# A change to a kernel

A Trainium2 kernel in raw Bass. Each change is traced through the code before it is run; then its result is given, and at the end why.

## The inputs

From the reference program:

~~~python
kernel_name = 'mk_macaron_d1_jaxref_r4_b288b8'
_drawn_inputs = setup_inputs
def setup_inputs(seed: int=0):
    np.random.seed(seed)
    _w = jnp.asarray
    def _L0_attn_setup():
        import jax, jax.numpy as jnp
        import numpy as np
        HIDDEN = 256
        HEADS = 16
        HEAD_DIM = HIDDEN // HEADS
        ROPE_BASE = 10000.0
        def _rope_cos_sin(seq_len, dim):
            inv_freq = 1.0 / ROPE_BASE ** (jnp.arange(0, dim, 2, dtype=jnp.float32) / dim)
            t = jnp.arange(seq_len, dtype=jnp.float32)
            freqs = jnp.einsum('i,j->ij', t, inv_freq)
            emb = jnp.concatenate([freqs, freqs], axis=-1)
            return (jnp.cos(emb), jnp.sin(emb))
        def _apply_rope(x, cos, sin):
            x1, x2 = (x[..., 0::2], x[..., 1::2])
            c = cos[..., :x1.shape[-1]]
            s = sin[..., :x1.shape[-1]]
            return jnp.concatenate([x1 * c - x2 * s, x1 * s + x2 * c], axis=-1)
        key = jax.random.key(seed)
        ks = jax.random.split(key, 9)
        B, S = (4, 512)
        lim = 1.0 / np.sqrt(HIDDEN)
        def lin(kw, kb):
            W = jax.random.uniform(kw, (HIDDEN, HIDDEN), jnp.float32, -lim, lim)
            b = jax.random.uniform(kb, (HIDDEN,), jnp.float32, -lim, lim)
            return (W, b)
        Wq, bq = lin(ks[0], ks[1])
        Wk, bk = lin(ks[2], ks[3])
        Wv, bv = lin(ks[4], ks[5])
        Wo, bo = lin(ks[6], ks[7])
        x = jax.random.normal(ks[8], (B, S, HIDDEN), jnp.float32)
        return {'x': x, 'Wq': Wq, 'bq': bq, 'Wk': Wk, 'bk': bk, 'Wv': Wv, 'bv': bv, 'Wo': Wo, 'bo': bo}
    _L0_attn_in = _L0_attn_setup()
    def _L0_ffn_setup():
        import jax, jax.numpy as jnp
        import numpy as np
        B, T, D, E, TOP_K = (4, 1024, 256, 8, 2)
        CAPACITY_FACTOR = 1.5
        key = jax.random.key(seed)
        k1, k2, k3 = jax.random.split(key, 3)
        x = jax.random.normal(k1, (B, T, D), dtype=jnp.float32)
        Wr = jax.random.normal(k2, (E, D), dtype=jnp.float32) * 0.02
        We = jax.random.normal(k3, (E, D, D), dtype=jnp.float32) * 0.02
        return {'x': x, 'Wr': Wr, 'We': We}
    _L0_ffn_in = _L0_ffn_setup()
    _d = {'L0_attn_x': _L0_attn_in['x'], 'L0_attn_Wq': _L0_attn_in['Wq'], 'L0_attn_bq': _L0_attn_in['bq'], 'L0_attn_Wk': _L0_attn_in['Wk'], 'L0_attn_bk': _L0_attn_in['bk'], 'L0_attn_Wv': _L0_attn_in['Wv'], 'L0_attn_bv': _L0_attn_in['bv'], 'L0_attn_Wo': _L0_attn_in['Wo'], 'L0_attn_bo': _L0_attn_in['bo'], 'L0_ffn_Wr': _L0_ffn_in['Wr'], 'L0_ffn_We': _L0_ffn_in['We']}
    _x0 = _d['L0_attn_x']
    _d['L0_attn_x'] = jax.random.normal(jax.random.fold_in(jax.random.key(seed), 1), (2, 4096, 256), dtype=_x0.dtype)
    del _x0
    return _d
def setup_inputs(seed=0):
    import zlib
    import numpy as np
    out = dict(_drawn_inputs(seed))
    spreads = {}
    factors = {'L0_attn_Wq': 8.0,
     'L0_attn_bq': 8.0,
     'L0_attn_Wk': 8.0,
     'L0_attn_bk': 8.0,
     'L0_attn_Wv': 6.153,
     'L0_attn_bv': 4.923,
     'L0_attn_bo': 3.107}
    for name, (base, spread) in spreads.items():
        noise = np.random.default_rng([zlib.crc32(name.encode()), seed]).standard_normal(out[name].shape)
        drawn = base * np.exp(spread * noise) if base else spread * noise
        out[name] = jnp.asarray(drawn.astype(out[name].dtype))
    for name, factor in factors.items():
        out[name] = (out[name] * factor).astype(out[name].dtype)
    return out
~~~

## The kernel

This version passes the check below. Parts that the changes do not touch are left out, as marked.

~~~python
import concourse.bass as bass
import numpy as np
from concourse import mybir
# ... lines 4 to 9 stand in the diff
P = 128
B, S, D = 2, 4096, 256
H, HD = 16, 16
E, TOPK = 8, 2
CAP = int(S * TOPK / E * 1.5) + 1
EPS = 1e-5
NC = D // P
NT = B * S // P
TG = 4
GT = TG * P
NG = NT // TG
GB = NG // B
SCALE = HD ** -0.5
DMA = 16
def hold(eng, sem, value, tick):
    eng.wait_ge(sem, value)
    eng.sem_inc(tick, 1)
class Chain:
    def __init__(self, eng, sem, per_round, rounds_done):
        self.eng, self.sem, self.per_round, self.n = eng, sem, per_round, 0
        self.base = rounds_done * per_round if rounds_done is not None else 0
    def add(self, ins):
        self.n += 1
        ins.then_inc(self.sem, 1)
    def settle(self):
        self.eng.wait_ge(self.sem, self.base + self.n)
    def step(self, ins):
        self.add(ins)
        self.settle()
# ... lines 39 to 42 left out
def norm_buffers(nc, ctx, name, ident, xnT, wr=None, logits=None):
    def sb(n, shape, dt=F32):
        return [ctx.enter_context(nc.sbuf_tensor(f"{name}_{n}{u}", shape, dt)) for u in range(2)]
    def sem(n):
        return nc.alloc_semaphore(f"{name}_{n}")
    nm = NormBuffers()
    nm.ident, nm.xnT, nm.wr, nm.logits = ident, xnT, wr, logits
    nm.xn, nm.xt = sb("xn", [P, TG, D]), sb("xt", [P, NC, GT])
    nm.stats, nm.mv = sb("stats", [P, TG, 6]), sb("mv", [P, TG, 2])
    nm.var, nm.root_, nm.r0, nm.r1, nm.rs = (sb(n, [P, TG]) for n in ("var", "root", "r0", "r1", "rs"))
    nm.pT = [ctx.enter_context(nc.psum_tensor(f"{name}_pT{c}", [P, GT], F32)) for c in range(NC)]
    if wr is not None:
        nm.pL = ctx.enter_context(nc.psum_tensor(f"{name}_pL", [P, TG * E], F32))
    nm.s_st = [sem(f"st{u}") for u in range(2)]
    nm.s_a = sem("stats")
    nm.s_b = sem("newton")
    nm.s_var = sem("var")
    nm.s_root = sem("root")
    nm.s_xn = sem("xn")
    nm.s_tr = sem("tr")
    nm.s_xt = sem("xt")
    nm.s_lg = sem("lg")
    nm.s_lc = sem("lc")
    nm.s_tick = sem("tick")
# ... lines 67 to 79 left out
        last = ve.bn_stats(nm.stats[u][:, i, :], x[:, i, :])
# ... lines 81 to 83 left out
        last = ve.bn_aggr(nm.mv[u][:, i, :], nm.stats[u][:, i, :])
# ... lines 85 to 102 left out
        last = ve.tensor_scalar(nm.xn[u][:, i, :], x[:, i, :], nm.mv[u][:, i, 0:1],
                                rs[:, i:i + 1], ALU.subtract, ALU.mult)
# ... lines 105 to 119 left out
        last = ac.activation(nm.xt[u][:, c, :], nm.pT[c][:, :], ACT.Copy)
# ... lines 121 to 142 left out
def norm_phase(nc, name, x, xnT, ident_in, Wr, logits):
    U = 4
    with ExitStack() as ctx:
        def sb(n, shape, dt=F32):
            return ctx.enter_context(nc.sbuf_tensor(f"{name}_{n}", shape, dt))
        def sem(n):
            return nc.alloc_semaphore(f"{name}_{n}")
# ... lines 150 to 153 left out
        nm = norm_buffers(nc, ctx, name + "_n", ident, xnT, wr, logits)
        with nc.Block() as block:
            @block.sync
            def _(sp):
                sp.dma_start(ident[:, :], ident_in).then_inc(s_c, DMA)
                sp.dma_start(wr[:, :, :], Wr).then_inc(s_c, DMA)
                def load(g, u):
                    sp.dma_start(xg[u][:, :, :], x[bass.ds(g, 1), :, :, :].rearrange("g p i d -> p (g i) d"))\
                      .then_inc(s_x[u], DMA)
# ... lines 163 to 217 left out
def route_phase(nc, name, logits, weight, consts, We, we, s_we):
    before_in, order_in = consts
    with ExitStack() as ctx:
        def sb(n, shape, dt=F32):
            return ctx.enter_context(nc.sbuf_tensor(f"{name}_{n}", shape, dt))
        N = NT * E
        before32 = sb("before32", [P, P])
        before = sb("before", [P, P], BF16)
# ... lines 226 to 239 left out
        s_c, s_ch, s_g, s_e, s_ma, s_mm = (nc.alloc_semaphore(f"{name}_{n}")
# ... lines 241 to 303 left out
def expert_phase(nc, name, x, xnT, we, s_we, weight, out, then=None):
    EP = 2
    NP = E // EP
    PAIRS = TG * NP
    STEPS = TG * E
    with ExitStack() as ctx:
        def sb(n, shape, dt=F32):
            return ctx.enter_context(nc.sbuf_tensor(f"{name}_{n}", shape, dt))
        def sem(n):
            return nc.alloc_semaphore(f"{name}_{n}")
# ... lines 314 to 317 left out
        ps = [ctx.enter_context(nc.psum_tensor(f"{name}_ps{k}", [P, EP * D], F32)) for k in range(NP)]
# ... lines 319 to 321 left out
        s_st = [sem(f"st{u}") for u in range(2)]
        s_mm = sem("mm")
        s_ac = sem("acc")
        s_tick = sem("tick")
        nm = None
# ... lines 327 to 336 left out
        with nc.Block() as block:
            @block.sync
            def _(sp):
                def load(g, u):
                    hold(sp, s_ac, g * STEPS + STEPS, s_tick)
                    sp.dma_start(xt[u][:, :, :], xnT[bass.ds(g, 1), :, :, :].rearrange("g p c t -> p (g c) t"))\
                      .then_inc(s_xt[u], DMA)
                    sp.dma_start(xg[u][:, :, :], x[bass.ds(g, 1), :, :, :].rearrange("g p i d -> p (g i) d"))\
                      .then_inc(s_x[u], DMA)
# ... lines 346 to 368 left out
            def _(pe):
# ... lines 370 to 372 left out
                def body(g, u, it, first):
                    pe.wait_ge(s_xt[u], it * DMA + DMA)
                    for i in range(TG):
                        for k in range(NP):
                            pe.wait_ge(s_ac, g * STEPS + (2 * STEPS + (i - 1) * E + (k + 1) * EP))
# ... lines 378 to 388 left out
            def _(ve):
                ve.sem_inc(s_ac, 2 * STEPS)
                for u in range(2):
                    ve.sem_inc(s_st[u], DMA)
                if nm:
                    norm_begin_vector(nm, ve)
                def body(g, u, it, first):
                    ve.wait_ge(s_x[u], it * DMA + DMA)
                    ve.wait_ge(s_st[u], it * DMA + DMA)
                    if nm:
                        ve.wait_ge(nm.s_xn, g + 1)
                    for i in range(TG):
                        for e in range(E):
                            n = i * E + e
                            if e % EP == 0:
                                ve.wait_ge(s_mm, g * PAIRS + (i * NP + e // EP + 1))
                            if e:
                                ve.wait_ge(s_ac, g * STEPS + (2 * STEPS + n))
                            src = xg if e == 0 else (acb, acc)[(e - 1) % 2]
                            dst = (acb, acc)[e % 2]
                            ve.scalar_tensor_tensor(
                                out=dst[u][:, i, :], in0=ps[e // EP][:, (e % EP) * D:(e % EP + 1) * D],
                                scalar=weight[:, bass.ds(g * TG + i, 1), e],
                                in1=src[u][:, i, :], op0=ALU.mult, op1=ALU.add).then_inc(s_ac, 1)
# ... lines 413 to 426 left out
                    groups(ac, body, lambda: norm_turned(nm, ac, NG - 1, NG // 2 - 1, 1))
def qkv_phase(nc, name, xnT, wts, biases, tables, parts, v_out):
    wqk_in, wv_in = wts
# ... lines 430 to 436 stand in the diff
        def sem(n):
            return nc.alloc_semaphore(f"{name}_{n}")
        wqk, wv = sb("wqk", [P, NC, 4, P]), sb("wv", [P, NC, D])
        bqk, bv, bs = sb("bqk", [P, 4]), sb("bv", [P, D]), sb("bs", [P, 4])
        xt = [sb(f"xt{r}", [P, NC, GT]) for r in range(R)]
        cs = [sb(f"cs{r}", [P, 2, GT]) for r in range(R)]
# ... lines 443 to 450 stand in the diff
        s_c = sem("const")
        s_bs = sem("bs")
        s_xt = [sem(f"xt{r}") for r in range(R)]
        s_cs = [sem(f"cs{r}") for r in range(R)]
        s_st = [sem(f"st{u}") for u in range(2)]
        s_sv = [sem(f"sv{u}") for u in range(2)]
        s_qk = sem("qk")
        s_v = sem("v")
        s_ev = sem("evac")
        s_vc = sem("vcopy")
        s_mu = sem("mult")
# ... lines 462 to 469 stand in the diff
            with eng.Fori(0, NG // R - 1) as it:
                for r in range(R):
# ... lines 472 to 474 left out
        def table(r):
            return [cs[r][:, k:k + 1, :].to_broadcast([P, 2, GT]) for k in range(2)]
        with nc.Block() as block:
            @block.sync
            def _(sp):
                for dst, src in ((wqk[:, :, :, :], wqk_in), (wv[:, :, :], wv_in), (bqk[:, :], bqk_in),
                                 (bv[:, :], bv_in)):
                    sp.dma_start(dst, src).then_inc(s_c, DMA)
                def load(g, r):
                    sp.dma_start(xt[r][:, :, :], xnT[bass.ds(g, 1), :, :, :].rearrange("g p c t -> p (g c) t"))\
                      .then_inc(s_xt[r], DMA)
                    for k, tab in enumerate((cos_in, sin_in)):
                        sp.dma_start(cs[r][:, k:k + 1, :], tab[:, bass.ds(g, 1), :]).then_inc(s_cs[r], DMA)
                for r in range(R):
                    load(r, r)
                def body(g, r, it, last):
                    u = r % 2
                    hold(sp, s_vc, g + 3, s_tick)
                    sp.dma_start(v_out[:, :, bass.ds(g, 1), :].rearrange("p h g n -> p h (g n)"),
                                 vt[u][:, :, :, :].rearrange("p h i d -> p h (i d)")).then_inc(s_sv[u], DMA)
                    hold(sp, s_lo, g + 2, s_tick)
                    for n in range(N_PARTS):
                        for half in range(2):
# ... lines 498 to 504 stand in the diff
                for u in range(2):
                    sp.wait_ge(s_st[u], DMA * (4 * N_PARTS * NG // 2 + 1))
# ... lines 507 to 527 left out
            def _(ac):
                ac.sem_inc(s_ev, 1)
                ac.wait_ge(s_c, 4 * DMA)
                ac.activation(bs[:, 0:2], bqk[:, 0:2], ACT.Copy, scale=SCALE)
                ac.activation(bs[:, 2:4], bqk[:, 2:4], ACT.Copy).then_inc(s_bs, 1)
                ac.wait_ge(s_bs, 1)
                def evacuate(g):
                    ac.wait_ge(s_qk, g + 1)
                    ac.wait_ge(s_r, g + 1)
                    for m in range(4):
                        dst = (ev, od)[m % 2]
                        act = ac.activation(dst[:, m // 2, :], pqk[m][:, :], ACT.Identity,
# ... lines 540 to 542 left out
                def body(g, r, it, last):
                    u = r % 2
                    ac.wait_ge(s_st[u], it * (4 * N_PARTS * DMA * R // 2) + (4 * N_PARTS * DMA * (r // 2) + DMA))
                    ac.wait_ge(s_r, g + 2)
# ... lines 547 to 558 stand in the diff
                    ve.sem_inc(s_st[u], DMA)
                    ve.sem_inc(s_sv[u], DMA)
                ve.wait_ge(s_c, 4 * DMA)
                def products(g, r, it):
# ... lines 563 to 565 left out
                    ve.wait_ge(s_r, g + 1)
                    ve.tensor_tensor(ec[:, :, :], ev[:, :, :], cos, ALU.mult)
# ... lines 568 to 574 stand in the diff
                def values(g, r, it):
                    u = r % 2
                    ve.wait_ge(s_v, g + 1)
                    ve.wait_ge(s_sv[u], it * (DMA * R // 2) + (DMA * (r // 2) + DMA))
                    for i in range(TG):
                        add = ve.tensor_tensor(
                            vt[u][:, :, i, :],
                            pv[2 * u + i // 2][:, (i % 2) * D:(i % 2 + 1) * D].rearrange("p (h d) -> p h d", d=HD),
                            bv[:, :].rearrange("p (h d) -> p h d", d=HD), ALU.add)
                    add.then_inc(s_vc, 1)
                products(0, 0, 0)
                rotate(0)
# ... lines 587 to 600 stand in the diff
                        values(*after)
                rounds(ve, body)
            @block.gpsimd
            def _(gp):
                def body(g, r, it, last):
                    cos, sin = table(r)
                    gp.wait_ge(s_cs[r], it * (2 * DMA) + 2 * DMA)
                    gp.wait_ge(s_ev, g + 2)
                    gp.wait_ge(s_r, g + 1)
                    gp.tensor_tensor(es[:, :, :], ev[:, :, :], sin, ALU.mult)
# ... lines 611 to 663 stand in the diff
        s_pv = sem("pv")
# ... lines 665 to 894 stand in the diff
    with ExitStack() as ctx:
        def sb(n, shape, dt=F32):
            return ctx.enter_context(nc.sbuf_tensor(f"{name}_{n}", shape, dt))
        def sem(n):
            return nc.alloc_semaphore(f"{name}_{n}")
        ident, wr = sb("ident", [P, P]), sb("wr", [P, NC, E])
        spread = sb("spread", [H, P])
# ... lines 902 to 907 left out
        an = [sb(f"an{u}", [P, NC, GT]) for u in range(2)]
# ... lines 909 to 912 left out
        py = [ctx.enter_context(nc.psum_tensor(f"{name}_py{k}", [P, 2 * D], F32)) for k in range(4)]
# ... lines 914 to 920 left out
        s_st = [sem(f"st{u}") for u in range(2)]
        s_pr = sem("pr")
        s_an = sem("an")
# ... lines 924 to 926 left out
        s_tick = sem("tick")
        nm = norm_buffers(nc, ctx, name + "_n", ident, xnT, wr, logits)
        rows = att[0:HD, :, :, :].rearrange("d h b s -> (d h) b s").rearrange("(c p) b s -> p c b s", p=P)
        sums = att[HD:HD + 1, :, :, :].rearrange("o h b s -> (o h) b s")
        with nc.Block() as block:
            @block.sync
            def _(sp):
                sp.dma_start(alls[:, :], sums.rearrange("h b s -> (h b s)").rearrange("(p n) -> p n", p=P))\
                  .then_inc(s_sum, DMA)
                for dst, src in ((ident[:, :], ident_in), (wr[:, :, :], Wr), (spread[:, :], spread_in),
                                 (wo[:, :, :], Wo), (bo_sb[:, :], bo)):
                    sp.dma_start(dst, src).then_inc(s_c, DMA)
                def load(g, u):
                    tokens = bass.ds(g * GT, GT)
                    for c in range(NC):
                        sp.dma_start(at[u][:, c, :], rows[:, c, :, :].rearrange("p b s -> p (b s)")[:, tokens])\
                          .then_inc(s_at[u], DMA)
                    sp.dma_start(xg[u][:, :, :], x[bass.ds(g, 1), :, :, :].rearrange("g p i d -> p (g i) d"))\
                      .then_inc(s_x[u], DMA)
# ... lines 946 to 1020 left out
            def _(gp):
                gp.wait_ge(s_c, 5 * DMA)
                with gp.Fori(0, NG // 2) as it:
                    for u in range(2):
                        gp.wait_ge(s_x[u], it * DMA + DMA)
                        gp.wait_ge(s_o, it * 2 + (u + 1))
# ... lines 1027 to 1030 left out
            def _(ve):
                ve.sem_inc(s_an, 1)
                ve.sem_inc(s_o, 2)
                for u in range(2):
                    ve.sem_inc(s_st[u], DMA)
# ... lines 1036 to 1045 left out
                def body(g, u, it, nth):
# ... lines 1047 to 1050 left out
                    ve.wait_ge(s_st[u], it * DMA + DMA)
# ... lines 1052 to 1068 left out
def program(nc, x, w, c, out):
    def grouped(ap):
        return ap.rearrange("(g i p) d -> g p i d", i=TG, p=P)
    def dram(n, shape, dt=F32):
        return nc.dram_tensor(n, shape, dt, kind="Internal").ap()
# ... lines 1074 to 1084 stand in the diff
        def ffn(name, x, xnT, out, then=None):
            with nc.sbuf_tensor(f"{name}_we", [P, NC, E, D], F32) as we:
                s_we = nc.alloc_semaphore(f"{name}_we")
                route_phase(nc, name + "r", logits, weight, (c["before"], c["order"]), w["We"], we, s_we)
                expert_phase(nc, name + "e", x, xnT, we, s_we, weight, out, then)
        norm_phase(nc, "f1n", grouped(x), xnT[0], c["ident"], w["Wr"], logits)
# ... lines 1091 to 1097 stand in the diff
def shape_constants():
    inv_freq = (np.float32(1.0) / np.float32(10000.0) ** (np.arange(0, HD, 2, dtype=np.float32) / np.float32(HD)))
    angle = np.arange(S, dtype=np.float32)[:, None] * inv_freq.astype(np.float32)[None, :]
    rows = np.repeat(np.arange(HD // 2), H)
    def table(f):
        t = f(angle).astype(np.float32)[:, rows].T.reshape(P, GB, GT)
        return np.ascontiguousarray(np.concatenate([t] * B, axis=1))
# ... lines 1105 to 1112 left out
def kernel(L0_attn_x, L0_attn_Wq, L0_attn_bq, L0_attn_Wk, L0_attn_bk, L0_attn_Wv, L0_attn_bv,
# ... lines 1114 to 1120 left out
    X = {n: np.asarray(a) for n, a in dict(
# ... lines 1122 to 1144 left out
~~~

## The check

Each version is built for the chip and then run in the instruction-level simulator with its race detector on. The run must end, and the outputs must be finite and agree with the reference within bounds. A version can fail by a data race, a semaphore race, a deadlock, NaN or inf, wrong values, a read of memory that it has not written, or a refusal by the build. The simulator fills memory that was never written with NaN and refuses most reads of bytes that still belong to an earlier tile.

## Change 1, to the kernel above

~~~diff
--- before.py
+++ after.py
@@ -4,6 +4,7 @@
 from contextlib import ExitStack
 F32 = mybir.dt.float32
 BF16 = mybir.dt.bfloat16
+F32R = mybir.dt.float32r
 ALU = mybir.AluOpType
 ACT = mybir.ActivationFunctionType
 AX = mybir.AxisListType
@@ -430,7 +431,7 @@
     bqk_in, bv_in = biases
     cos_in, sin_in = tables
     R = 4
-    N_PARTS = 3
+    N_PARTS = 2
     with ExitStack() as ctx:
         def sb(n, shape, dt=F32):
             return ctx.enter_context(nc.sbuf_tensor(f"{name}_{n}", shape, dt))
@@ -443,8 +444,7 @@
         ev, od = sb("even", [P, 2, GT]), sb("odd", [P, 2, GT])
         ec, es, oc, os_ = (sb(n, [P, 2, GT]) for n in ("ec", "es", "oc", "os"))
         rot = sb("rot", [P, 2, 2, GT])
-        rest = sb("rest", [P, 2, 2, GT])
-        pt = [[sb(f"part{n}{u}", [P, 2, 2, GT], BF16) for n in range(N_PARTS)] for u in range(2)]
+        pt = [[sb(f"part{n}{u}", [P, 2, 2, GT], F32R) for n in range(N_PARTS)] for u in range(2)]
         vt = [sb(f"v{u}", [P, H, TG, HD]) for u in range(2)]
         pqk = [ctx.enter_context(nc.psum_tensor(f"{name}_pqk{k}", [P, GT], F32)) for k in range(4)]
         pv = [ctx.enter_context(nc.psum_tensor(f"{name}_pv{k}", [P, 2 * D], F32)) for k in range(4)]
@@ -462,8 +462,6 @@
         s_po = sem("pool")
         s_r = sem("rot")
         s_hi = sem("hi")
-        s_r1 = sem("rest")
-        s_mi = sem("mid")
         s_lo = sem("lo")
         s_tick = sem("tick")
         def rounds(eng, body):
@@ -498,7 +496,7 @@
                             for w in range(2):
                                 sp.dma_start(
                                     parts[w][n, half, :, bass.ds(g, 1), :].rearrange("p g t -> p (g t)"),
-                                    pt[u][n][:, half, w, :]).then_inc(s_st[u], DMA)
+                                    pt[u][n][:, half, w, :].bitcast(F32)).then_inc(s_st[u], DMA)
                     if not isinstance(g, int):
                         load(g + R, r)
                 rounds(sp, body)
@@ -547,12 +545,10 @@
                     ac.activation(pt[u][0][:, :, :, :], rot[:, :, :, :], ACT.Copy).then_inc(s_hi, 1)
                     if not last:
                         evacuate(g + 1)
-                    ac.wait_ge(s_r1, g + 2)
-                    ac.activation(pt[u][1][:, :, :, :], rest[:, :, :, :], ACT.Copy).then_inc(s_mi, 1)
                 rounds(ac, body)
             @block.vector
             def _(ve):
-                for s in (s_r, s_r1, s_lo):
+                for s in (s_r, s_lo):
                     ve.sem_inc(s, 1)
                 ve.sem_inc(s_vc, 2)
                 for u in range(2):
@@ -568,7 +564,7 @@
                     ve.tensor_tensor(os_[:, :, :], od[:, :, :], sin, ALU.mult).then_inc(s_mu, 1)
                 def rotate(g):
                     ve.wait_ge(s_mu, g + 1)
-                    ve.wait_ge(s_r1, g + 1)
+                    ve.wait_ge(s_lo, g + 1)
                     ve.tensor_tensor(rot[:, 0, :, :], ec[:, :, :], os_[:, :, :], ALU.subtract)
                     ve.wait_ge(s_po, g + 1)
                     ve.tensor_tensor(rot[:, 1, :, :], es[:, :, :], oc[:, :, :], ALU.add).then_inc(s_r, 1)
@@ -587,14 +583,10 @@
                 values(0, 0, 0)
                 def body(g, r, it, last):
                     u, after = r % 2, (g + 1, (r + 1) % R, it + (r + 1) // R)
-                    ve.wait_ge(s_hi, g + 1)
-                    ve.wait_ge(s_lo, g + 1)
-                    ve.tensor_tensor(rest[:, :, :, :], rot[:, :, :, :], pt[u][0][:, :, :, :],
-                                     ALU.subtract).then_inc(s_r1, 1)
                     if not last:
                         products(*after)
-                    ve.wait_ge(s_mi, g + 1)
-                    ve.tensor_tensor(pt[u][2][:, :, :, :], rest[:, :, :, :], pt[u][1][:, :, :, :],
+                    ve.wait_ge(s_hi, g + 1)
+                    ve.tensor_tensor(pt[u][1][:, :, :, :], rot[:, :, :, :], pt[u][0][:, :, :, :].bitcast(F32),
                                      ALU.subtract).then_inc(s_lo, 1)
                     if not last:
                         rotate(g + 1)
@@ -611,53 +603,57 @@
                     gp.tensor_tensor(oc[:, :, :], od[:, :, :], cos, ALU.mult).then_inc(s_po, 1)
                 rounds(gp, body)
 def attend_phase(nc, name, parts, v_in, out, rows_dram):
-    q_parts, k_parts = parts
-    NH = B * H
+    NPAIR = B * H // 2
+    PB = NPAIR // B
     QB = 512
-    QUAD = 4
-    QU = QUAD * QB
+    NQ = 2
+    QU = NQ * QB
     SB = S // QU
     KT = S // P
-    TQ = QU // P
-    KC = 2
-    TERMS = [(0, 0), (0, 1), (0, 2), (1, 0), (1, 1), (2, 0)]
+    TI = QU // P
+    CW = 2 * QB
+    CQ = S // CW
+    TQ = 2 * TI
+    TERMS = [(0, 0), (1, 0), (0, 1)]
     ROWS = HD * len(TERMS)
+    HALF = P // 2
     NB = 2
     NS = 3
     NX = 4
+    LAG = 2
+    QUAD = 2 * NQ
     TILES = KT * QUAD
-    COPY_AT = QUAD
-    SLOTS = TILES + 1
-    AHEAD = TILES // 4
-    PAIRS = TQ * S // (QB * KC)
+    COPY_AT = QUAD + 2
+    EVENTS = TILES + 1
+    E0 = 8
+    STEPS = TI * CQ
+    AHEAD = 8
+    RED = 2 * STEPS
     W = 32
-    CH = 6
+    CH = 3
     BL = 32
-    assert SLOTS % NS == 0 and KT % NX == 0 and PAIRS * KC == TILES and SB == 2
-    assert AHEAD % (S // QB) == 0 and AHEAD // KC > CH
+    assert EVENTS % NS == 0 and KT % NX == 0 and STEPS == KT and SB == 4 and PB == 8
     with ExitStack() as ctx:
         def sb(n, shape, dt=F32):
             return ctx.enter_context(nc.sbuf_tensor(f"{name}_{n}", shape, dt))
         def sem(n):
             return nc.alloc_semaphore(f"{name}_{n}")
-        Q = [sb(f"q{p}", [P, S], BF16) for p in range(NB)]
-        K = [sb(f"k{p}", [P, S], BF16) for p in range(NB)]
-        vst = [sb(f"vst{p}", [P, KT, HD]) for p in range(NB)]
-        V = [sb(f"v{p}", [P, KT, W]) for p in range(NB)]
-        Vl = sb("vlast", [P, W])
+        Q = [sb(f"q{p}", [P, S], F32R) for p in range(NB)]
+        K = [sb(f"k{p}", [P, S], F32R) for p in range(NB)]
+        vst = [sb(f"vst{p}", [P, 2, KT, HD]) for p in range(NB)]
+        V = [sb(f"v{p}", [P, 2, KT, W]) for p in range(NB)]
         Ex = [sb(f"ex{j}", [P, QB]) for j in range(NX * QUAD)]
         O = sb("o", [P, QB])
-        mx = sb("mx", [P, TQ, PAIRS // TQ])
-        nm, rest, rest2 = sb("nm", [P, TQ]), sb("rest", [P, TQ]), sb("rest2", [P, TQ])
-        m3 = sb("m3", [P, 2 * BL], BF16)
-        m3T = sb("m3T", [P, 2 * BL], BF16)
+        mx = sb("mx", [P, TQ, CQ])
+        nm = sb("nm", [P, TQ])
+        m2 = sb("m2", [P, 2 * TQ], F32R)
+        m2T = sb("m2T", [P, 2 * TQ], F32R)
         ps = [ctx.enter_context(nc.psum_tensor(f"{name}_s{k}", [P, QB], F32)) for k in range(NS)]
-        pm = [ctx.enter_context(nc.psum_tensor(f"{name}_m{k}", [P, KC * QB], F32)) for k in range(2)]
+        pm = [ctx.enter_context(nc.psum_tensor(f"{name}_m{k}", [P, CW], F32)) for k in range(2)]
         po = ctx.enter_context(nc.psum_tensor(f"{name}_po", [P, QB], F32))
         s_ld = [sem(f"load{p}") for p in range(NB)]
         s_lv = [sem(f"loadv{p}") for p in range(NB)]
         s_vh = sem("vh")
-        s_vl = sem("vl")
         s_one = sem("ones")
         s_s = sem("scores")
         s_e = sem("exp")
@@ -665,230 +661,231 @@
         s_m = sem("mtile")
         s_mr = sem("mred")
         s_ch = sem("chain")
-        s_m3 = sem("m3")
+        s_m2 = sem("m2")
         s_row = sem("rowout")
         s_mq = sem("mq")
         s_out = sem("out")
         s_tick = sem("tick")
-        LOADS = 2 * len(TERMS)
-        def slot(j):
-            return j if j < COPY_AT else j + 1
-        def load(sp, p, h):
-            for t, (a, b) in enumerate(TERMS):
-                rows = slice(HD * t, HD * (t + 1))
-                for dst, src in ((Q[p][rows, :], q_parts[a]), (K[p][rows, :], k_parts[b])):
-                    sp.dma_start(dst, src[:, bass.ds(h, 1), :].rearrange("r h s -> r (h s)"))\
-                      .then_inc(s_ld[p], DMA)
-            sp.dma_start(vst[p][:, :, :],
-                         v_in[:, bass.ds(h, 1), :].rearrange("p h n -> p (h n)").rearrange("p (k d) -> p k d", d=HD))\
-              .then_inc(s_lv[p], DMA)
-        def heads(eng, step):
-            full = (NH - 2) // NB
-            assert full * NB == NH - 2
+        LOADS = 2 * 2 * len(TERMS)
+        def head(k, w):
+            return (k % PB) * (2 * B) + k // PB + B * w
+        def event(t):
+            return t if t < COPY_AT else t + 1
+        def load(sp, p, k):
+            for w in range(2):
+                for t, (a, b) in enumerate(TERMS):
+                    rows = slice(HALF * w + HD * t, HALF * w + HD * (t + 1))
+                    for dst, src in ((Q[p][rows, :], q_parts[a]), (K[p][rows, :], k_parts[b])):
+                        sp.dma_start(dst.bitcast(F32), src[:, bass.ds(head(k, w), 1), :].rearrange("r h s -> r (h s)"))\
+                          .then_inc(s_ld[p], DMA)
+                sp.dma_start(vst[p][:, w, :, :],
+                             v_in[:, bass.ds(head(k, w), 1), :].rearrange("p h n -> p (h n)")
+                             .rearrange("p (k d) -> p k d", d=HD)).then_inc(s_lv[p], DMA)
+        q_parts, k_parts = parts
+        def pairs(eng, step):
+            full = (NPAIR - 2) // NB
+            assert full * NB == NPAIR - 2
             with eng.Fori(0, full) as n:
                 for r in range(NB):
                     step(r, n * NB + r, n, True)
-            step(0, NH - 2, full, True)
-            step(1, NH - 1, full, False)
+            step(0, NPAIR - 2, full, True)
+            step(1, NPAIR - 1, full, False)
         with nc.Block() as block:
             @block.sync
             def _(sp):
+                hold(sp, s_one, 1, s_tick)
                 load(sp, 0, 0)
-                def rows_of_max(p, sb_, w):
-                    hold(sp, s_m3, w + 3, s_tick)
-                    sp.dma_start(rows_dram[bass.ds(w, 1), :, :].rearrange("w p r -> p (w r)"), m3T[:, :])\
+                def rows_of_max(p, sb_, v):
+                    hold(sp, s_m2, v + 3, s_tick)
+                    sp.dma_start(rows_dram[bass.ds(v, 1), :, :].rearrange("w p r -> p (w r)"), m2T[:, :].bitcast(F32))\
                       .then_inc(s_row, DMA)
-                    hold(sp, s_row, w * DMA + 3 * DMA, s_tick)
-                    src = rows_dram[bass.ds(w, 1), :, :].rearrange("w (b c) r -> b (w c) r", b=P // BL)
-                    for k in range(3):
-                        c, half = TQ * k % BL, TQ * k // BL
-                        sp.dma_start(
-                            Q[p][ROWS + k:ROWS + k + 1, bass.ds(sb_ * QU, QU)]
-                            .rearrange("p (i b r) -> p i b r", b=P // BL, r=BL),
-                            src[:, c:c + TQ, half * BL:(half + 1) * BL].rearrange("b i r -> i b r").unsqueeze(0))\
-                          .then_inc(s_mq, DMA)
-                    hold(sp, s_mq, w * (3 * DMA) + 3 * DMA, s_tick)
+                    hold(sp, s_row, v * DMA + 3 * DMA, s_tick)
+                    src = rows_dram[bass.ds(v, 1), :, :].rearrange("w (b c) r -> b (w c) r", b=P // BL)
+                    for w in range(2):
+                        for n in range(2):
+                            row, c = HALF * w + ROWS + n, TQ * n + TI * w
+                            sp.dma_start(
+                                Q[p][row:row + 1, sb_ * QU:(sb_ + 1) * QU].bitcast(F32)
+                                .rearrange("p (i b r) -> p i b r", b=P // BL, r=BL),
+                                src[:, c:c + TI, :].rearrange("b i r -> i b r").unsqueeze(0)).then_inc(s_mq, DMA)
+                    hold(sp, s_mq, v * (4 * DMA) + 4 * DMA, s_tick)
                 rows_of_max(0, 0, 0)
-                def step(r, h, n, more):
+                hold(sp, s_one, 2, s_tick)
+                def step(r, k, n, more):
                     if more:
-                        hold(sp, s_pv, h * (SB * KT) + (NX - 1 + 1), s_tick)
-                        hold(sp, s_vh, h + 1, s_tick)
-                        load(sp, 1 - r, h + 1)
+                        hold(sp, s_s, k * (SB * TILES) + 1, s_tick)
+                        hold(sp, s_vh, k + 1, s_tick)
+                        load(sp, 1 - r, k + 1)
                     for sb_ in range(SB):
-                        u = h * SB + sb_
+                        u = k * SB + sb_
                         if sb_ < SB - 1:
                             rows_of_max(r, sb_ + 1, u + 1)
                         elif more:
                             rows_of_max(1 - r, 0, u + 1)
-                        hold(sp, s_e, u * SLOTS + (SLOTS + COPY_AT + 1 + NS), s_tick)
-                        for g in range(QUAD):
-                            sp.dma_start(out[:, bass.ds(h, 1), bass.ds(sb_ * QU + g * QB, QB)]
-                                         .rearrange("d h s -> d (h s)"),
-                                         O[W * g:W * g + HD + 1, :]).then_inc(s_out, DMA)
-                heads(sp, step)
-                sp.wait_ge(s_out, (NH * SB + 2) * QUAD * DMA)
+                        hold(sp, s_e, u * EVENTS + (EVENTS + COPY_AT + 1 + E0), s_tick)
+                        for g in range(NQ):
+                            for w in range(2):
+                                t = W * (2 * g + w)
+                                sp.dma_start(out[:, bass.ds(head(k, w), 1), sb_ * QU + g * QB:sb_ * QU + (g + 1) * QB]
+                                             .rearrange("d h s -> d (h s)"),
+                                             O[t:t + HD + 1, :]).then_inc(s_out, DMA)
+                pairs(sp, step)
+                sp.wait_ge(s_out, (NPAIR * SB + 2) * QUAD * DMA)
             @block.gpsimd
             def _(gp):
                 for p in range(NB):
-                    gp.memset(V[p][:, :, :], 0.0)
-                gp.memset(Vl[:, :], 1.0)
-                for j in range(QUAD):
-                    last = gp.memset(Ex[(NX - 1) * QUAD + j][:, :], 1.0)
-                last.then_inc(s_one, 1)
-                gp.wait_ge(s_one, 1)
+                    for w in range(2):
+                        last = gp.memset(K[p][HALF * w + BL:HALF * (w + 1), :], 1.0)
+                    last.then_inc(s_one, 1)
                 for p in range(NB):
-                    last = gp.memset(V[p][:, :, HD:HD + 1], 1.0)
-                last.then_inc(s_one, 1)
-                gp.wait_ge(s_one, 2)
-                for p in range(NB):
-                    last = gp.memset(K[p][ROWS:ROWS + 3, :], 1.0)
+                    gp.memset(V[p][:, :, :, :], 0.0)
+                for j in range(LAG * QUAD):
+                    last = gp.memset(Ex[(NX - LAG) * QUAD + j][:, :], 1.0)
                 last.then_inc(s_one, 1)
                 gp.wait_ge(s_one, 3)
+                for p in range(NB):
+                    last = gp.memset(V[p][:, :, :, HD:HD + 1], 1.0)
+                last.then_inc(s_one, 1)
+                gp.wait_ge(s_one, 4)
                 def fill(p, n):
-                    hold(gp, s_lv[p], n * DMA + DMA, s_tick)
-                    gp.tensor_copy(V[p][:, :, 0:HD], vst[p][:, :, :]).then_inc(s_vh, 1)
+                    hold(gp, s_lv[p], n * (2 * DMA) + 2 * DMA, s_tick)
+                    gp.tensor_copy(V[p][:, :, :, 0:HD], vst[p][:, :, :, :]).then_inc(s_vh, 1)
                 fill(0, 0)
-                def step(r, h, n, more):
-                    hold(gp, s_pv, h * (SB * KT) + (NX - 1 + 1), s_tick)
-                    hold(gp, s_vh, h + 1, s_tick)
-                    gp.tensor_copy(Vl[:, :], V[r][:, KT - 1, :]).then_inc(s_vl, 1)
+                def step(r, k, n, more):
                     if more:
+                        hold(gp, s_pv, k * (SB * KT) + (LAG + LAG), s_tick)
                         fill(1 - r, n + r)
-                heads(gp, step)
+                pairs(gp, step)
             @block.tensor
             def _(pe):
-                pe.sem_inc(s_pv, NX - 1)
-                pe.sem_inc(s_vl, 1)
-                pe.wait_ge(s_one, 2)
-                def max_chunk(k, p, column, w):
-                    c = k % (S // QB)
-                    if c % KC == 0:
-                        pe.wait_ge(s_mr, w * PAIRS + (k // KC + 1))
-                    ins = pe.matmul(pm[(k // KC) % 2][:, (c % KC) * QB:(c % KC + 1) * QB],
-                                    Q[p][0:ROWS, bass.ds(column, P)],
-                                    K[p][0:ROWS, c * QB:(c + 1) * QB], start=True, stop=True)
-                    if c % KC == KC - 1:
+                pe.sem_inc(s_pv, LAG)
+                pe.sem_inc(s_s, 1)
+                def max_chunk(m, half, p, base, v):
+                    i, c, w = m // CQ, m % CQ, half // 2
+                    h = half % 2
+                    if h == 0:
+                        pe.wait_ge(s_mr, v * RED + (2 * m + w + 1))
+                    rows = slice(HALF * w, HALF * w + ROWS)
+                    ins = pe.matmul(pm[w][:, h * QB:(h + 1) * QB],
+                                    Q[p][rows, base + i * P:base + (i + 1) * P],
+                                    K[p][rows, c * CW + h * QB:c * CW + (h + 1) * QB], start=True, stop=True)
+                    if h == 1:
                         ins.then_inc(s_m, 1)
-                def find(k, r, sb_, u, more, loaded):
-                    ahead = sb_ + 1 + (k + AHEAD) // TILES
-                    k = (k + AHEAD) % TILES
+                def find(j, half, r, sb_, u, more, loaded):
+                    ahead = sb_ + 1 + (j + AHEAD) // STEPS
+                    m = (j + AHEAD) % STEPS
                     if ahead >= SB and not more:
                         return
-                    if ahead == SB and k == 0:
+                    if ahead == SB and m == 0 and half == 0:
                         hold(pe, *loaded, s_tick)
-                    max_chunk(k, r if ahead < SB else 1 - r,
-                              ahead % SB * QU + k // (S // QB) * P, u + (ahead - sb_))
-                def times_v(v, j, start=None, stop=None):
-                    for g in range(QUAD):
-                        last = pe.matmul(po[W * g:W * (g + 1), :], v, Ex[QUAD * (j % NX) + g][:, :],
-                                         start=(j == 0) if start is None else start,
-                                         stop=(j == KT - 1) if stop is None else stop)
+                    max_chunk(m, half, r if ahead < SB else 1 - r, ahead % SB * QU, u + (ahead - sb_))
+                def score(t, j, g, w, p, sb_, u):
+                    rows = slice(HALF * w, HALF * w + ROWS + 2)
+                    pe.wait_ge(s_e, u * EVENTS + (event(t) - NS + 1 + E0))
+                    pe.matmul(ps[event(t) % NS][:, :], K[p][rows, j * P:(j + 1) * P],
+                              Q[p][rows, sb_ * QU + g * QB:sb_ * QU + (g + 1) * QB],
+                              start=True, stop=True).then_inc(s_s, 1)
+                def times_v(p, j, start, stop):
+                    for g in range(NQ):
+                        for w in range(2):
+                            t = 2 * g + w
+                            last = pe.matmul(po[W * t:W * (t + 1), :], V[p][:, w, j, :], Ex[QUAD * (j % NX) + t][:, :],
+                                             start=start, stop=stop)
                     return last
-                def last_quad(u, set_apart):
-                    pe.wait_ge(s_vl, set_apart)
-                    pe.wait_ge(s_e, u * SLOTS + NS)
-                    times_v(Vl[:, :], KT - 1).then_inc(s_pv, 1)
-                def unit(p, sb_, u, h, more, loaded):
-                    pe.wait_ge(s_mq, u * (3 * DMA) + 3 * DMA)
+                def unit(p, sb_, u, more, loaded):
+                    pe.wait_ge(s_mq, u * (4 * DMA) + 4 * DMA)
                     for j in range(KT):
-                        for g in range(QUAD):
-                            k = j * QUAD + g
-                            pe.wait_ge(s_e, u * SLOTS + (slot(k) + 1))
-                            pe.matmul(ps[slot(k) % NS][:, :], K[p][0:ROWS + 3, j * P:(j + 1) * P],
-                                      Q[p][0:ROWS + 3, sb_ * QU + g * QB:sb_ * QU + (g + 1) * QB],
-                                      start=True, stop=True).then_inc(s_s, 1)
-                            find(k, p, sb_, u, more, loaded)
-                        if j == 0:
-                            last_quad(u, h + sb_ + 1)
-                        else:
-                            pe.wait_ge(s_e, u * SLOTS + (max(slot(QUAD * j - 1), COPY_AT) + 1 + NS))
-                            times_v(V[p][:, j - 1, :], j - 1).then_inc(s_pv, 1)
-                times_v(Vl[:, :], NX - 1, True, False)
+                        for half in range(2):
+                            w = 1 - half
+                            for g in range(NQ):
+                                find(j, 2 * half + g, p, sb_, u, more, loaded)
+                                score(QUAD * j + 2 * half + g, j, g, w, p, sb_, u)
+                            if half == 0:
+                                if j < LAG:
+                                    old = KT + j - LAG
+                                    pe.wait_ge(s_e, u * EVENTS + (event(QUAD * old + QUAD - 1) + 1 + E0 - EVENTS))
+                                    times_v(p if sb_ else 1 - p, old, False, j == LAG - 1).then_inc(s_pv, 1)
+                                else:
+                                    pe.wait_ge(s_e, u * EVENTS + (max(event(QUAD * (j - LAG) + QUAD - 1),
+                                                                      COPY_AT if j == LAG else 0) + 1 + E0))
+                                    times_v(p, j - LAG, j == LAG, False).then_inc(s_pv, 1)
+                pe.wait_ge(s_one, 4)
+                times_v(1, KT - 1, True, False)
                 pe.wait_ge(s_ld[0], LOADS * DMA)
-                with pe.Fori(0, (TILES + AHEAD) // (S // QB)) as i:
-                    for c in range(S // QB):
-                        if c % KC == 0:
-                            pe.wait_ge(s_mr, i * (S // QB // KC) + (c // KC + 1))
-                        ins = pe.matmul(pm[(c // KC) % 2][:, (c % KC) * QB:(c % KC + 1) * QB],
-                                        Q[0][0:ROWS, bass.ds(i * P, P)],
-                                        K[0][0:ROWS, c * QB:(c + 1) * QB], start=True, stop=True)
-                        if c % KC == KC - 1:
-                            ins.then_inc(s_m, 1)
-                pe.wait_ge(s_one, 3)
-                def step(r, h, n, more):
-                    hold(pe, s_vh, h + 1, s_tick)
+                for m in range(STEPS + AHEAD):
+                    for half in (0, 2, 1, 3):
+                        max_chunk(m % STEPS, half, 0, m // STEPS * QU, m // STEPS)
+                def step(r, k, n, more):
+                    hold(pe, s_vh, k + 1, s_tick)
                     loaded = s_ld[1 - r], (n + r) * (LOADS * DMA) + LOADS * DMA
                     for sb_ in range(SB):
-                        unit(r, sb_, h * SB + sb_, h, more, loaded)
-                heads(pe, step)
-                last_quad(NH * SB, NH + 1)
+                        unit(r, sb_, k * SB + sb_, more, loaded)
+                pairs(pe, step)
+                for j in range(LAG):
+                    pe.wait_ge(s_e, NPAIR * SB * EVENTS + (event(QUAD * (KT + j - LAG) + QUAD - 1) + 1 + E0 - EVENTS))
+                    times_v(1, KT + j - LAG, False, j == LAG - 1).then_inc(s_pv, 1)
             @block.scalar
             def _(ac):
-                ac.sem_inc(s_e, NS)
+                ac.sem_inc(s_e, E0)
                 def take_output(u):
-                    ac.wait_ge(s_pv, u * KT + (NX - 1 + 1))
+                    ac.wait_ge(s_pv, u * KT + 2 * LAG)
                     ac.wait_ge(s_out, u * (QUAD * DMA) + QUAD * DMA)
                     ac.activation(O[:, :], po[:, :], ACT.Copy).then_inc(s_e, 1)
                 def unit(u):
-                    for k in range(TILES):
-                        if k % QUAD == 0:
-                            ac.wait_ge(s_pv, u * KT + (k // QUAD + 1))
-                        ac.wait_ge(s_s, u * TILES + (k + 1))
-                        ac.activation(Ex[k % (NX * QUAD)][:, :], ps[slot(k) % NS][:, :], ACT.Exp)\
+                    for t in range(TILES):
+                        j, half, g = t // QUAD, t % QUAD // 2, t % 2
+                        if t % QUAD == 0:
+                            ac.wait_ge(s_pv, u * KT + (j - NX + 2 * LAG + 1))
+                        ac.wait_ge(s_s, u * TILES + (t + 2))
+                        ac.activation(Ex[QUAD * (j % NX) + 2 * g + 1 - half][:, :], ps[event(t) % NS][:, :], ACT.Exp)\
                           .then_inc(s_e, 1)
-                        if k == COPY_AT - 1:
+                        if t == COPY_AT - 1:
                             take_output(u)
-                def step(r, h, n, more):
+                def step(r, k, n, more):
                     with ac.Fori(0, SB) as sb_:
-                        unit(h * SB + sb_)
-                heads(ac, step)
-                take_output(NH * SB)
-                ac.wait_ge(s_e, NH * SB * SLOTS + (NS + 1))
+                        unit(k * SB + sb_)
+                pairs(ac, step)
+                take_output(NPAIR * SB)
+                ac.wait_ge(s_e, NPAIR * SB * EVENTS + (E0 + 1))
                 ac.sem_inc(s_e, COPY_AT)
             @block.vector
             def _(ve):
                 ve.sem_inc(s_mr, 2)
                 ve.sem_inc(s_out, 2 * QUAD * DMA)
                 ve.sem_inc(s_row, 2 * DMA)
-                ve.sem_inc(s_m3, 1)
-                ve.memset(m3[:, :], 0.0)
+                ve.sem_inc(s_m2, 1)
                 ve.memset(nm[:, :], 0.0).then_inc(s_ch, 1)
-                def find_max(k, w):
+                def find_max(k, v):
+                    m, w = k // 2, k % 2
                     if k == 0:
-                        ve.wait_ge(s_ch, w * CH + 1)
-                    ve.wait_ge(s_m, w * PAIRS + (k + 1))
-                    per = PAIRS // TQ
-                    ve.tensor_reduce(out=mx[:, k // per, k % per:k % per + 1], in_=pm[k % 2][:, :],
-                                     op=ALU.max, axis=AX.X).then_inc(s_mr, 1)
-                def split(n, w):
-                    ve.wait_ge(s_ch, w * CH + (n + 1))
-                    part = [m3[:, TQ * k:TQ * (k + 1)] for k in range(3)]
+                        ve.wait_ge(s_ch, v * CH + 1)
+                    ve.wait_ge(s_m, v * RED + (k + 1))
+                    i, c = w * TI + m // CQ, m % CQ
+                    ve.tensor_reduce(out=mx[:, i, c:c + 1], in_=pm[w][:, :], op=ALU.max, axis=AX.X)\
+                      .then_inc(s_mr, 1)
+                def split(n, v):
+                    ve.wait_ge(s_ch, v * CH + (n + 1))
+                    high, low = m2[:, 0:TQ], m2[:, TQ:2 * TQ]
                     if n == 0:
-                        ve.wait_ge(s_m3, w + 1)
-                        ve.tensor_copy(part[0], nm[:, :]).then_inc(s_ch, 1)
+                        ve.wait_ge(s_m2, v + 1)
+                        ve.tensor_copy(high, nm[:, :]).then_inc(s_ch, 1)
                     if n == 1:
-                        ve.tensor_tensor(rest[:, :], nm[:, :], part[0], ALU.subtract).then_inc(s_ch, 1)
+                        ve.tensor_tensor(low, nm[:, :], high.bitcast(F32), ALU.subtract).then_inc(s_ch, 1)
                     if n == 2:
-                        ve.tensor_copy(part[1], rest[:, :]).then_inc(s_ch, 1)
-                    if n == 3:
-                        ve.tensor_tensor(rest2[:, :], rest[:, :], part[1], ALU.subtract).then_inc(s_ch, 1)
-                    if n == 4:
-                        ve.tensor_copy(part[2], rest2[:, :]).then_inc(s_ch, 1)
-                    if n == 5:
-                        ve.wait_ge(s_row, w * DMA + DMA)
-                        ve.transpose(m3T[:, :], m3[:, :]).then_inc(s_m3, 1)
-                def unit(w):
-                    for k in range(PAIRS):
-                        find_max(k, w)
+                        ve.wait_ge(s_row, v * DMA + DMA)
+                        ve.transpose(m2T[:, :], m2[:, :]).then_inc(s_m2, 1)
+                def unit(v):
+                    for k in range(RED):
+                        find_max(k, v)
                         if k < CH:
-                            split(k, w)
-                    ve.wait_ge(s_mr, w * PAIRS + (PAIRS + 2))
+                            split(k, v)
+                    ve.wait_ge(s_mr, v * RED + (RED + 2))
                     ve.tensor_reduce(out=nm[:, :], in_=mx[:, :, :], op=ALU.max, axis=AX.X, negate=True)\
                       .then_inc(s_ch, 1)
-                with ve.Fori(0, NH * SB) as w:
-                    unit(w)
-                for k in range(CH):
-                    split(k, NH * SB)
+                with ve.Fori(0, NPAIR * SB) as v:
+                    unit(v)
+                for n in range(CH):
+                    split(n, NPAIR * SB)
 def out_phase(nc, name, x, att, rec_dram, Wo, bo, consts, out, then):
     ident_in, spread_in = consts
     xnT, Wr, logits = then
@@ -1074,11 +1071,11 @@
     x1 = dram("after_ffn1", (NG, P, TG, D))
     x2 = dram("after_attention", (NG, P, TG, D))
     xnT = [dram(f"normalised{k}", (NG, P, NC, GT)) for k in range(3)]
-    qk = [dram(f"{n}_parts", (3, 2, P, NG, GT), BF16) for n in "qk"]
+    qk = [dram(f"{n}_parts", (2, 2, P, NG, GT)) for n in "qk"]
     vd = dram("v_by_head", (P, H, NG, TG * HD))
     att = dram("attended", (HD + 1, H, B, S))
     recs = dram("reciprocals", (H, B, S))
-    rows = dram("max_rows", (B * H * S // 2048, P, 64), BF16)
+    rows = dram("max_rows", (B * H * S // 2048, P, 32))
     with ExitStack() as ctx:
         logits = ctx.enter_context(nc.sbuf_tensor("logits", [P, NT * E], F32))
         weight = ctx.enter_context(nc.sbuf_tensor("weight", [P, NT, E], F32))
@@ -1091,7 +1088,7 @@
         ffn("f1", grouped(x), xnT[0], x1, (c["ident"], xnT[1]))
         qkv_phase(nc, "ap", xnT[1], (w["Wqk"], w["Wv"]), (w["bqk"], w["bv"]), (c["cos"], c["sin"]), qk, vd)
         attend_phase(nc, "at",
-                     [[t[k].rearrange("f (j h) (b g) t -> (f j) (h b) (g t)", h=H, b=B) for k in range(3)] for t in qk],
+                     [[t[k].rearrange("f (j h) (b g) t -> (f j) (h b) (g t)", h=H, b=B) for k in range(2)] for t in qk],
                      vd.rearrange("p h (b g) n -> p (h b) (g n)", b=B), att.rearrange("d h b s -> d (h b) s"), rows)
         out_phase(nc, "ao", x1, att, recs, w["Wo"], w["bo"], (c["ident"], c["spread"]), x2, (xnT[2], w["Wr"], logits))
         ffn("f2", x2, xnT[2], grouped(out))
~~~

### Trace

1. Hunks, in order.
- `F32R` is named. In `qkv_phase` `N_PARTS` goes 3→2, `rest` is dropped, and `pt` becomes F32R.
- `s_r1` and `s_mi` go. The store gains `.bitcast(F32)`.
- ScalarE loses the middle-part copy. VectorE issues `products` first, then forms `pt[u][1]`, and `rotate` waits on `s_lo`.
- `attend_phase` is rewritten: head pairs at partitions 0 and 64, `pm[w]` per head, `LAG = 2`, `E0 = 8`, a new dtype for Q/K, new V/m2 shapes, and new waits on every queue.
- `program` resizes the DRAM scratch `parts` and `rows`.

2. qkv: does losing `s_r1` let `rot` be overwritten? `s_r` and `s_lo` start at 1. rotate(g) leaves `s_r` at g+2, hi(g) leaves `s_hi` at g+1, and the low part of g leaves `s_lo` at g+2. rotate(g+1) waits `s_lo >= g+2`, and that low part itself waited `s_hi >= g+1`. Both readers of `rot` have finished, so this is covered.

3. qkv cycle? products(g+1) needs evacuate(g+1), issued by ScalarE after hi(g), which needs `s_r >= g+2` from rotate(g), already done. No cycle. Reuse of `pt[u][1]`: ScalarE waits `s_st[u]` before hi(g), and VectorE writes after `s_hi`, so the order is transitive. Store counts per group are 4·`N_PARTS` = 8, and both the wait and the final wait use `N_PARTS`. SyncE stores after `s_lo >= g+2`, which implies hi too.

4. Space. qkv: before, rest 8 KiB plus 6×4 KiB; after, 4×8 KiB. Both are 32 KiB. attend: Q and K 64, V 16, vst 8, Ex 32, O 2 KiB, about 122 KiB. PSUM: ps 3 banks, pm 2×2, po 1, making 8.

5. Initial contents. `K[p]` rows 32–63 and 96–127 are set to 1. `load` then overwrites rows 32–47 and 96–111 after SyncE holds `s_one` at 1 (p=0) or 2 (p=1). The score reads `ROWS + 2` = 50 rows, and rows 48 and 49 of K are ones. Q rows 48 and 49 come from `rows_of_max`. Unwritten Q rows 50–63 lie outside both `rows` slices. The dummy output uses Ex 8..15, which `(NX - LAG) * QUAD` = 8 fills, and V[1], zeroed with its ones column before `s_one` reaches 4. PE waits for 4. Nothing unwritten is read.

6. Score slots. `s_e` starts at 8; event e done gives u·129+e+9. A score waits for u·129+event−3+9, so event−3 is done. 129 is divisible by 3, so the slots run on. At u=1, event 0 needs 129+6 = 135, the previous unit's event 126, slot 0: right. Different row tiles must not write one bank together, as the Trainium skill's PSUM page warns. ps reuse follows the exp of its last user, and `pm[w]` serves only row tile w. po always uses all 128 rows, with quadrants selected by column.

7. Could the output copy at event 6 lock PE and ScalarE? Copy needs `s_pv` u·32+4. It starts at 2, and positions j=0 and 1 add two. Position 1's times_v comes after scores t=4,5, whose waits are events 1 and 2. Its own wait for old=31 is u·129+128+1+8−129 = u·129+8, met at the previous unit's end. So copy proceeds. Score t=8 is event 9 and waits for copy. times_v at j=2 (start) waits for max(3, 6)+9, so po is read before restart. No lock, and no po conflict.

8. Ex reuse: ScalarE at j waits u·32+j+1. Position j−2, which consumes tile j−4, leaves 2+(j−1) = j+1. Right. Ex index `2*g+1-half` equals 2g+w, as times_v reads it.

9. Max pipeline. PE waits `s_mr` k+1 for k=2m+w, starting at 2: reduction k−2 is done. In units the order is halves 0,1 (w=0), then 2,3 (w=1). The prologue's 0,2,1,3 also increments w=0 before w=1. VectorE takes k in that order, and RED = 64 = 2·8·4. `s_ch` gains two splits plus one reduce per unit, CH=3.

10. Is a row write ever waiting for a chunk never issued? rows_of_max(v) needs `s_m2` v+3, the split in VectorE's unit v+1, which needs its first three reductions. The prologue issues 40 steps, 8 into unit 1. In unit u, j=24 begins unit u+2. For the last unit, `split(n, NPAIR * SB)` after the loop serves. `s_row` starts at 32: m2T overwriting at v waits 16v+16, the store of v−2. Each row load is followed by a hold on the full 64 of `s_mq`, so no increments mix.

11. Row layout: m2 columns are 16·n+8·w+i. The 32×32 transpose puts column c at partition 32b+c, entry r. The load sends (i,b,r) to query i·128+32b+r. Right. F32 scratch has 64 entries of 32 columns, 64 units.

12. Double buffers. Q and K of pair k+1 are loaded after `s_s >= k·512+1`; with the initial 1, all scores of pair k−1 are done. Its max chunks were earlier on PE, whose MATMULs complete in order by the Trainium skill's TensorE page. V fill waits `s_pv` k·128+4, both lagged tiles of pair k−1. PE holds `s_ld` at sb=2, j=24, targets (n+r)·192+192, matching 12 DMAs of 16.

13. Output. Hold u·129+129+6+1+8 is copy of unit u. At the end ScalarE adds one copy and 6: N·129+8+1+6, equal. `O` is rewritten only after `s_out` u·64+64, from an initial 128. `head` gives (k%8)·4+k//8+2w, which is h=2(k%8)+w, b=k//8, within 0..31; it needs symbolic % and // on a loop value, whose handling the Trainium skill does not say.

14. Operands: F32R memset, transpose and two-part subtraction stay SBUF-only. GpSimd touches no PSUM. Values keep hi·hi, lo·hi and hi·lo, and the maximum uses the same terms. The F32R parts are written by compute engines under F32R, then copied as bits.

15. Forecast: no fault followed. The riskiest access is po restarting at j=2 under the lagged product, closed by `COPY_AT if j == LAG`. What remains is a builder objection to F32R operands or to the symbolic head index.

Verdict before the run: it passes the check (chance of passing: 80 in 100).

### Result

The version was refused by the build.

~~~text
AssertionError: memset: ap has dtype dt.float32r, which MEMSET cannot write (the compiler back end fails NEFF generation with NCC_IXCG864, an ISA check); memset a float32 bitcast of the access pattern instead, ap.bitcast(dt.float32), which fills it with the constant's float32 bits (a float32r matmul truncates the low 12 mantissa bits of whatever the tile holds)
  line 1139, in kernel: program(nc, aps["x"], aps, {k: aps["c_" + k] for k in consts}, out)
  line 1090, in program: attend_phase(nc, "at",
  line 734, in attend_phase: @block.gpsimd
  line 738, in _: last = gp.memset(K[p][HALF * w + BL:HALF * (w + 1), :], 1.0)
~~~

## Trying a fix

The build refuses a MEMSET whose output is dt.float32r. The traceback's line 738 is the K fill on GpSimd. The change declares `K` with F32R instead of BF16, and it leaves `gp.memset(K[p][HALF * w + BL:HALF * (w + 1), :], 1.0)` writing under that dtype, so no kernel is built. Both buffers and both halves pass through this one line. The repair has to write the same 1.0 bits through an F32 view while the matmuls keep `K` as F32R; 1.0 has no mantissa bits for the truncation to lose. The other printed memsets write F32 tiles: `V`, `Ex` and `nm`. The remaining instruction in `attend_phase` that only moves bits under F32R is `ve.transpose` on `m2`, which comes later in the build. It is given the same view as a precaution.

~~~diff
--- before.py
+++ after.py
@@ -736,5 +736,5 @@
                 for p in range(NB):
                     for w in range(2):
-                        last = gp.memset(K[p][HALF * w + BL:HALF * (w + 1), :], 1.0)
+                        last = gp.memset(K[p][HALF * w + BL:HALF * (w + 1), :].bitcast(F32), 1.0)
                     last.then_inc(s_one, 1)
                 for p in range(NB):
@@ -874,5 +874,5 @@
                     if n == 2:
                         ve.wait_ge(s_row, v * DMA + DMA)
-                        ve.transpose(m2T[:, :], m2[:, :]).then_inc(s_m2, 1)
+                        ve.transpose(m2T[:, :].bitcast(F32), m2[:, :].bitcast(F32)).then_inc(s_m2, 1)
                 def unit(v):
                     for k in range(RED):
~~~

The fill now has the dtype that the message asks for, with the same bytes, partitions and `s_one` counts. The transpose moves the same 4-byte words. No space or wait changes. The SyncE block, with its symbolic head index, was already built before line 734, so that doubt is gone. What remains is hidden behind the refusal: the F32R matmuls at partition 64, the VectorE writes to `m2`, the semaphore orders and the accuracy of two parts. These weigh moderately. Chance of passing: 77 in 100.

The patched version failed with a data race.

~~~text
RaceCondition: Serialization hazard (Pool instruction with Q7 core 0 writing SBUF partitions 32-47 then Pool instruction with Q7 core 2 writing SBUF partitions 32-47): the earlier instruction is Pool instruction #42 and engine Pool is only synchronized with Pool instructions through #39 when the current instruction issues; two Q7 cores both reading, or both writing, the same 16 SBUF partitions at the same time can corrupt data and hang the Pool engine (seen on trn2 hardware). Make the Pool engine wait for the earlier instruction's completion before it issues the current one.
Earlier instruction:
I-4121 :  PL Memset out=[dt.float32@at_k1_set+131072:[[4096, 32], [1, 4096]]] mode=Const constant=1065353216 
Current instruction:
I-4123 :  PL Memset out=[dt.float32@at_v0_set:[[2048, 128], [1, 2048]]] mode=Const constant=0 
~~~

### A second try, on top of the first

The first fault is gone: the kernel builds, and a fault that the refusal hid now shows. Pool's K fills start at partition 32 or 96, so Q7 core 0 writes partitions 32-47 of `K[1]` in the earlier instruction (#42). The fill of `V[0]` starts at partition 0 on 128 partitions, so there core 2 writes partitions 32-47. Nothing in Pool's queue waits between them: `last.then_inc(s_one, 1)` is counted by SyncE, and Pool's first wait is the later `gp.wait_ge(s_one, 3)`. Putting the K fills ahead of the V fills set this off. Pool must see the K fills complete before `gp.memset(V[p][:, :, :, :], 0.0)`. A wait for `p + 1` after each increment supplies that; the last one is for 2, and it covers the fills from partition 96 too.

~~~diff
--- before.py
+++ after.py
@@ -738,4 +738,5 @@
                         last = gp.memset(K[p][HALF * w + BL:HALF * (w + 1), :].bitcast(F32), 1.0)
                     last.then_inc(s_one, 1)
+                    gp.wait_ge(s_one, p + 1)
                 for p in range(NB):
                     gp.memset(V[p][:, :, :, :], 0.0)
~~~

The second fill of one K buffer comes behind the first in Pool's queue, so its increment stands for both, and the wait for 2 precedes the first V fill. Later Pool instructions here all start at partition 0 with 128 partitions, so the core split no longer changes. The waits need only Pool's own increments, so they cannot lock, and every `s_one` total stays. Semaphore orders in the rewritten queues and the two-part accuracy are still untested by the run. Chance of passing: 75 in 100.

The patched version passed the check.

The last run confirms that the wait before the V fills removes the reported Pool hazard and that no further fault follows in the check; the patched version was not run on a chip. The patch cures the fault. It gives up only the overlap of the fills: the wait for 2 is what the V fills need, and the wait for 1 is extra order. One `gp.wait_ge(s_one, 2)` after the loop is another place. No run tested the two `.bitcast(F32)` on the transpose alone, so whether they are needed is not proven.

## Why change 1 failed

Two rules decide the case. The first is the message's: MEMSET writes no float32r. Before the change `K` was BF16, which kept its fill legal.

The second is that Pool's program order does not hold back one Q7 core until another has finished. The Trainium skill's GPSIMD page says that consecutive Pool instructions are no barrier between the cores. Which core serves a partition follows from the operand's start partition, so two fills that start at different partitions can put two cores on the same 16 partitions, even in different tensors. Pool then has to wait for the earlier fill's completion.

Before the change the V, `Vl` and `Ex` fills came first, all from partition 0. The fill of `K[p][ROWS:ROWS + 3, :]` stood behind `gp.wait_ge(s_one, 2)`, so everything from partition 0 had completed before the start partition changed.

On a chip. The build refuses this version, so no program exists and nothing reaches a chip.

The trace in hindsight. Step 14 stopped short: "F32R memset, transpose and two-part subtraction stay SBUF-only." It checked which memory the operands lie in, not whether each instruction may write or read dtype float32r. Step 15's forecast, "no fault followed", was false; it left "a builder objection to F32R operands" as a residue without saying which instruction.

Listing every use of an F32R buffer would have brought the memset up: the DMAs and the subtractions' inputs go through `.bitcast(F32)`, while the memset takes `K[p]` bare. The matmuls, the activation into `pt[u][0]`, the `ve.tensor_copy` into `high`, the subtractions' outputs and `ve.transpose(m2T[:, :], m2[:, :])` take F32R bare too, so each opcode needed its own check.

Step 5 followed what the Pool fills leave in memory, when SyncE may overwrite it and when PE may read it, but not the order of the fills among themselves. Writing the start partition beside each Pool instruction would have shown the change from 96 to 0 with no wait between.

Step 13's doubt about `head` is answered: the patched version keeps it and builds. The numbers of steps 2, 4, 6 to 9, 11 and 12 recount correctly.

To carry over. When a change gives a buffer dtype float32r, list every instruction that touches it under that dtype and check each opcode; a memset of it must go through `.bitcast(F32)`. When a change adds or reorders Pool instructions or moves their start partitions, compare the start partitions, and where two would put different cores on the same 16 partitions, both reading or both writing, make Pool wait for the earlier one.
